# A change to a kernel

A Trainium2 kernel in Tile. Each change is traced through the code before it is run; then its result is given, and at the end why.

## The reference

~~~python
import numpy as np
import jax
import jax.numpy as jnp
def _softmax(x, axis=-1):
    return jax.nn.softmax(x, axis=axis)
def _gelu(x):
    return jax.nn.gelu(x, approximate=True)
def _silu(x):
    return jax.nn.silu(x)
def _sigmoid(x):
    return jax.nn.sigmoid(x)
def _layernorm(x, axis=-1, eps=1e-05):
    m = jnp.mean(x, axis=axis, keepdims=True)
    v = jnp.var(x, axis=axis, keepdims=True)
    return (x - m) / jnp.sqrt(v + eps)
def _scatter_add(tgt, idx, src, axis=0):
    return tgt.at[idx].add(src)
def _segment_sum(src, seg, n):
    return jax.ops.segment_sum(src, seg, n)
kernel_name = 'mk_prb_d1_jaxref_r4_b26716'
def setup_inputs(seed: int=0):
    np.random.seed(seed)
    _w = jnp.asarray
    def _L0_attn_setup():
        import jax, jax.numpy as jnp
        import numpy as np
        import math
        D_MODEL = 512
        NUM_HEADS = 16
        HEAD_DIM = D_MODEL // NUM_HEADS
        key = jax.random.key(seed)
        k_x, k_wqkv, k_bqkv, k_wo, k_bo = jax.random.split(key, 5)
        B, S = (2, 512)
        scale = 1.0 / math.sqrt(D_MODEL)
        return {'x': jax.random.normal(k_x, (B, S, D_MODEL), dtype=jnp.float32), 'w_qkv': jax.random.normal(k_wqkv, (3 * D_MODEL, D_MODEL), dtype=jnp.float32) * scale, 'b_qkv': jax.random.normal(k_bqkv, (3 * D_MODEL,), dtype=jnp.float32) * 0.01, 'w_out': jax.random.normal(k_wo, (D_MODEL, D_MODEL), dtype=jnp.float32) * scale, 'b_out': jax.random.normal(k_bo, (D_MODEL,), dtype=jnp.float32) * 0.01}
    _L0_attn_in = _L0_attn_setup()
    def _L0_ffn_setup():
        import jax, jax.numpy as jnp
        import numpy as np
        HIDDEN = 512
        INTER = 1408
        B, S = (2, 512)
        def _ternary(key, shape):
            return jax.random.randint(key, shape, -1, 2).astype(jnp.float32)
        key = jax.random.key(seed)
        ks = jax.random.split(key, 7)
        x = jax.random.normal(ks[0], (B, S, HIDDEN), dtype=jnp.float32)
        gate_w = _ternary(ks[1], (INTER, HIDDEN))
        up_w = _ternary(ks[2], (INTER, HIDDEN))
        down_w = _ternary(ks[3], (HIDDEN, INTER))
        gate_s = jax.random.uniform(ks[4], (INTER,), minval=0.01, maxval=0.1, dtype=jnp.float32)
        up_s = jax.random.uniform(ks[5], (INTER,), minval=0.01, maxval=0.1, dtype=jnp.float32)
        down_s = jax.random.uniform(ks[6], (HIDDEN,), minval=0.01, maxval=0.1, dtype=jnp.float32)
        return {'x': x, 'gate_w': gate_w, 'up_w': up_w, 'down_w': down_w, 'gate_s': gate_s, 'up_s': up_s, 'down_s': down_s}
    _L0_ffn_in = _L0_ffn_setup()
    _d = {'L0_attn_x': _L0_attn_in['x'], 'L0_attn_w_qkv': _L0_attn_in['w_qkv'], 'L0_attn_b_qkv': _L0_attn_in['b_qkv'], 'L0_attn_w_out': _L0_attn_in['w_out'], 'L0_attn_b_out': _L0_attn_in['b_out'], 'L0_ffn_gate_w': _L0_ffn_in['gate_w'], 'L0_ffn_up_w': _L0_ffn_in['up_w'], 'L0_ffn_down_w': _L0_ffn_in['down_w'], 'L0_ffn_gate_s': _L0_ffn_in['gate_s'], 'L0_ffn_up_s': _L0_ffn_in['up_s'], 'L0_ffn_down_s': _L0_ffn_in['down_s']}
    _x0 = _d['L0_attn_x']
    _d['L0_attn_x'] = jax.random.normal(jax.random.fold_in(jax.random.key(seed), 1), (16, 512, 512), dtype=_x0.dtype)
    del _x0
    return _d
def reference(L0_attn_x, L0_attn_w_qkv, L0_attn_b_qkv, L0_attn_w_out, L0_attn_b_out, L0_ffn_gate_w, L0_ffn_up_w, L0_ffn_down_w, L0_ffn_gate_s, L0_ffn_up_s, L0_ffn_down_s):
    def _L0_attn_ref(x, w_qkv, b_qkv, w_out, b_out):
        import jax, jax.numpy as jnp
        import numpy as np
        import math
        D_MODEL = 512
        NUM_HEADS = 16
        HEAD_DIM = D_MODEL // NUM_HEADS
        B, S, D = x.shape
        H, Hd = (NUM_HEADS, HEAD_DIM)
        qkv = jnp.einsum('bsd,ed->bse', x, w_qkv) + b_qkv
        qkv = qkv.reshape(B, S, 3, H, Hd)
        q = jnp.transpose(qkv[:, :, 0], (0, 2, 1, 3))
        k = jnp.transpose(qkv[:, :, 1], (0, 2, 1, 3))
        v = jnp.transpose(qkv[:, :, 2], (0, 2, 1, 3))
        scores = jnp.einsum('bhqd,bhkd->bhqk', q, k) / math.sqrt(Hd)
        causal = jnp.triu(jnp.full((S, S), -jnp.inf, dtype=scores.dtype), k=1)
        scores = scores + causal[None, None]
        attn = jax.nn.softmax(scores, axis=-1)
        out = jnp.einsum('bhqk,bhkd->bhqd', attn, v)
        out = jnp.transpose(out, (0, 2, 1, 3)).reshape(B, S, D)
        return jnp.einsum('bsd,ed->bse', out, w_out) + b_out
    def _L0_ffn_ref(x, gate_w, up_w, down_w, gate_s, up_s, down_s):
        import jax, jax.numpy as jnp
        import numpy as np
        HIDDEN = 512
        INTER = 1408
        B, S = (2, 512)
        def _ternary(key, shape):
            return jax.random.randint(key, shape, -1, 2).astype(jnp.float32)
        b, s, h = x.shape
        xf = x.reshape(b * s, h)
        g = jnp.einsum('th,ih->ti', xf, gate_w) * gate_s
        u = jnp.einsum('th,ih->ti', xf, up_w) * up_s
        hdn = jax.nn.silu(g) * u
        out = jnp.einsum('ti,hi->th', hdn, down_w) * down_s
        return out.reshape(b, s, -1)
    x = L0_attn_x
    xn = _layernorm(x, axis=-1)
    x = x + _L0_attn_ref(xn, L0_attn_w_qkv, L0_attn_b_qkv, L0_attn_w_out, L0_attn_b_out) + _L0_ffn_ref(xn, L0_ffn_gate_w, L0_ffn_up_w, L0_ffn_down_w, L0_ffn_gate_s, L0_ffn_up_s, L0_ffn_down_s)
    return x
_drawn_inputs = setup_inputs
def setup_inputs(seed=0):
    import zlib
    import numpy as np
    out = dict(_drawn_inputs(seed))
    spreads = {}
    factors = {'L0_attn_b_qkv': 8.0, 'L0_attn_b_out': 8.0}
    for name, (base, spread) in spreads.items():
        noise = np.random.default_rng([zlib.crc32(name.encode()), seed]).standard_normal(out[name].shape)
        drawn = base * np.exp(spread * noise) if base else spread * noise
        out[name] = jnp.asarray(drawn.astype(out[name].dtype))
    for name, factor in factors.items():
        out[name] = (out[name] * factor).astype(out[name].dtype)
    return out
~~~

## The kernel

This version passes the check below.

~~~python
import math
from contextlib import ExitStack
import concourse.bass as bass
import concourse.tile as tile
from concourse import mybir
from concourse.masks import make_identity
from concourse._compat import with_exitstack
F16 = mybir.dt.float16
F32 = mybir.dt.float32
I32 = mybir.dt.int32
AF = mybir.ActivationFunctionType
ALU = mybir.AluOpType
AX = mybir.AxisListType
PSUM = bass.MemoryType.PSUM
NB, S, D = 16, 512, 512
H, HD = 16, 32
I = 1408
P = 128
KC = D // P
IC = I // P
NT = S // P
NG = H // 4
EPS = 1e-5
KROW = 99
def newton_rsqrt(nc, y, v, t):
    yi = y.bitcast(I32)
    nc.vector.tensor_scalar(yi, v.bitcast(I32), 1, None, ALU.logical_shift_right)
    nc.vector.tensor_scalar(yi, yi, -1, 0x5F3759DF, ALU.mult, ALU.add)
    for _ in range(3):
        nc.vector.scalar_tensor_tensor(t, v, -0.5, y, ALU.mult, ALU.mult)
        nc.vector.tensor_tensor(t, t, y, ALU.mult)
        nc.vector.scalar_tensor_tensor(y, t, 1.5, y, ALU.add, ALU.mult)
@with_exitstack
def fast_path(ctx, tc, good, x, wqkvT, bqk, bv, woT, bo, wgT, wuT, wdT, gs, us, dsc, out):
    nc = tc.nc
    pool = lambda name, **kw: ctx.enter_context(tc.tile_pool(name=name, bufs=1, **kw))
    cp = pool("const")
    wk = pool("work")
    pp = pool("psum", space=PSUM)
    def tmp32(name, tag="tmp32", bufs=4):
        return wk.tile([P, 512], F32, tag=tag, name=name, bufs=bufs)
    def tmp16(name):
        return wk.tile([P, 512], F16, tag="tmp16", name=name, bufs=4)
    def mm(name, dt=F32):
        return pp.tile([P, 512], dt, tag="mm", name=name, bufs=3)
    ident = cp.tile([P, P], F32, name="ident")
    make_identity(nc, ident)
    ident16 = cp.tile([P, P], F16, name="ident16")
    nc.vector.tensor_copy(ident16, ident)
    sel = cp.tile([32, 4, P], F16, name="sel")
    sel16 = cp.tile([32, 16], F32, name="sel16")
    nc.vector.tensor_tensor(sel16, ident[0:32, 0:16], ident[0:32, 16:32], ALU.add)
    nc.vector.tensor_copy(
        sel.rearrange("p i (j d) -> p (i j) d", j=4), sel16.unsqueeze(2).to_broadcast([32, 16, 32])
    )
    mask = cp.tile([P, 512], mybir.dt.bfloat16, name="mask")
    nc.gpsimd.memset(mask, 0.0)
    nc.gpsimd.affine_select(
        mask[:, 384:512], mask[:, 384:512], [[-1, P]], ALU.is_ge, -1e30, base=0, channel_multiplier=1
    )
    bqk_c = cp.tile([P, 8], F32, name="bqk_c")
    bv_b = cp.tile([P, 512], F32, name="bv_b")
    bo_b = cp.tile([P, 512], F32, name="bo_b")
    ds_b = cp.tile([P, 512], F32, name="ds_b")
    gt_c = cp.tile([P, IC], F32, name="gt_c")
    gu_c = cp.tile([P, IC], F32, name="gu_c")
    flags = cp.tile([P, 48], F32, name="flags")
    vmin = cp.tile([P, NT], F32, name="vmin")
    nc.gpsimd.memset(vmin, 3e38)
    def absmax(col, src, axis=AX.X):
        nc.vector.tensor_reduce(flags[:, col : col + 1], src, axis, ALU.max, apply_absolute_value=True)
    def small_constants():
        nc.sync.dma_start(bqk_c, bqk)
        nc.sync.dma_start(bv_b, bv.partition_broadcast(P))
        gsus = tmp32("gsus", "r32", 1)
        gs_c, us_c = gsus[:, 0:IC], gsus[:, IC : 2 * IC]
        nc.sync.dma_start(gs_c, gs)
        nc.sync.dma_start(us_c, us)
        nc.sync.dma_start(bo_b, bo.partition_broadcast(P))
        nc.sync.dma_start(ds_b, dsc.partition_broadcast(P))
        nc.vector.tensor_scalar(bqk_c[:, 0:4], bqk_c[:, 0:4], 16.0 / math.sqrt(HD), None, ALU.mult)
        nc.vector.tensor_scalar(bqk_c[:, 4:8], bqk_c[:, 4:8], 8.0, None, ALU.mult)
        nc.vector.tensor_scalar(bv_b, bv_b, 32.0, None, ALU.mult)
        absmax(42, bqk_c[:, 0:4])
        absmax(43, bqk_c[:, 4:8])
        absmax(44, bv_b)
        absmax(45, gs_c)
        absmax(46, us_c)
        nc.vector.tensor_scalar(gt_c, gs_c, 2.0 ** -11, None, ALU.mult)
        nc.vector.scalar_tensor_tensor(gu_c, gs_c, 2.0 ** -17, us_c, ALU.mult, ALU.mult)
    NS = 2
    QSt = [cp.tile([P, 4, 512], F16, name=f"QS{n}") for n in range(NS)]
    KSt = [cp.tile([P, 4, 512], F16, name=f"KS{n}") for n in range(NS)]
    for n in range(NS):
        nc.gpsimd.memset(KSt[n][96:99], 2.0 ** -9)
        nc.gpsimd.memset(KSt[n][96:98], 4.0)
        nc.gpsimd.memset(KSt[n][96:97], 8192.0)
    wq_h = cp.tile([P, KC, 3 * D], F16, name="wq_h")
    wq_l = cp.tile([P, KC, 3 * D], F16, name="wq_l")
    wo_h = cp.tile([P, KC, D], F16, name="wo_h")
    wo_l = cp.tile([P, KC, D], F16, name="wo_l")
    wg = cp.tile([P, KC, I], F16, name="wg")
    wu = cp.tile([P, KC, I], F16, name="wu")
    wd = cp.tile([P, IC, D], F16, name="wd")
    stage_tags = (["tmp32"] * 4 + ["y"] * 4 + ["p32"] * 3 + ["xr"]) * 2
    stage_bufs = dict(tmp32=4, y=4, p32=3, xr=1)
    def load_split(src, h, l, name, tag):
        t = tmp32(name, tag, stage_bufs[tag])
        nc.sync.dma_start(t, src)
        nc.scalar.mul(h, t, 256.0)
        nc.vector.scalar_tensor_tensor(l, t, 256.0, h, ALU.mult, ALU.subtract)
    def load_wqkv(part):
        cols = slice(part * 512, part * 512 + 512)
        for kc in range(KC):
            load_split(
                wqkvT[kc * P : (kc + 1) * P, cols], wq_h[:, kc, cols], wq_l[:, kc, cols], f"wq_{part}_{kc}",
                stage_tags.pop(0),
            )
    def load_wo(kc):
        load_split(woT[kc * P : (kc + 1) * P, :], wo_h[:, kc, :], wo_l[:, kc, :], f"wo_{kc}", "y")
    def load_gu(c0):
        c1 = min(c0 + 512, I)
        for dst, src in ((wg, wgT), (wu, wuT)):
            nc.gpsimd.dma_start(dst[:, :, c0:c1], src[:, c0:c1].rearrange("(k p) f -> p k f", p=P))
    def load_wd(i0, i1):
        nc.gpsimd.dma_start(
            wd[:, i0:i1, :], wdT[i0 * P : i1 * P, :].rearrange("(k p) f -> p k f", p=P)
        )
    events = []
    def at(when, fn, *a):
        events.append((when, len(events), fn, a))
    def late(fn, *a):
        with tc.issue_after(last["rowmax"].ins):
            fn(*a)
    class Fill:
        def __init__(self):
            self.items, self.total = [], 0.0
        def pe(self, dur, fn, *a):
            self.items.append((dur, fn, a))
            self.total += dur
        def after(self, lag, fn, *a):
            self.items.append((None, fn, a, lag))
        def place(self, t0, length):
            t, k = t0, length / max(self.total, 1e-9)
            for it in self.items:
                if it[0] is None:
                    at(t + it[3], it[1], *it[2])
                else:
                    at(t, it[1], *it[2])
                    t += it[0] * k
    def mm_group(f, ps, ops, piece=4):
        n = len(ops)
        def run(k0, k1):
            for k in range(k0, k1):
                l, r = ops[k]()
                nc.tensor.matmul(ps(), l, r, start=(k == 0), stop=(k == n - 1))
        for k0 in range(0, n, piece):
            k1 = min(k0 + piece, n)
            f.pe(0.2135 * (k1 - k0), run, k0, k1)
    class Lazy:
        def __init__(self, make):
            self.make, self.t = make, None
        def __call__(self):
            if self.t is None:
                self.t = self.make()
            return self.t
    st = [dict() for _ in range(NB)]
    grp = {}
    last = {}
    def ln_load(b):
        s = st[b]
        s["xs"] = []
        for tb in range(NT):
            xc = wk.tile([P, 512], F32, tag="xc", name=f"xc_{b}_{tb}", bufs=4)
            nc.sync.dma_start(xc, x[b, tb * P : (tb + 1) * P, :])
            s["xs"].append(xc)
        s["mv"] = wk.tile([P, NT, 2], F32, tag="mv", name=f"mv_{b}", bufs=2)
        s["bs"] = wk.tile([P, NT, 6], F32, tag="bs", name=f"bs_{b}", bufs=1)
    def ln_stat(b, tb):
        s = st[b]
        nc.vector.bn_stats(s["bs"][:, tb, :], s["xs"][tb])
        nc.vector.bn_aggr(s["mv"][:, tb, :], s["bs"][:, tb, :])
    def ln_rstd(b):
        s = st[b]
        v, y, t = (wk.tile([P, NT], F32, tag="ln_" + n, name=f"ln_{n}_{b}", bufs=1) for n in "vyt")
        nc.vector.tensor_scalar(v, s["mv"][:, :, 1], EPS, 2.0 ** -20, ALU.add, ALU.mult)
        nc.vector.tensor_tensor(vmin, vmin, s["mv"][:, :, 1], ALU.min)
        newton_rsqrt(nc, y, v, t)
        s["rstd"] = y
    def ln_norm(b, tb):
        s = st[b]
        xc = s["xs"][tb]
        nc.vector.tensor_scalar(
            xc, xc, s["mv"][:, tb, 0:1], s["rstd"][:, tb : tb + 1], ALU.subtract, ALU.mult
        )
    def ln_tr(f, b, kc):
        s = st[b]
        ps = Lazy(lambda: mm(f"lnT_{b}_{kc}"))
        def tr():
            if kc == 0:
                s["xh"] = wk.tile([P, KC, 512], F16, tag="xh", name=f"xh_{b}", bufs=2)
                s["xl"] = wk.tile([P, KC, 512], F16, tag="xl", name=f"xl_{b}", bufs=2)
            for tb in range(NT):
                nc.tensor.transpose(
                    ps()[:, tb * P : (tb + 1) * P], s["xs"][tb][:, kc * P : (kc + 1) * P], ident
                )
        f.pe(0.45, tr)
        f.after(0.3, lambda: nc.scalar.copy(s["xh"][:, kc, :], ps()))
        f.after(1.0, lambda: nc.vector.tensor_tensor(s["xl"][:, kc, :], ps(), s["xh"][:, kc, :], ALU.subtract))
    def qk_proj(f, b, g, which):
        s = st[b]
        off = which * 512 + g * P
        nm = f"{b}_{g}_{which}"
        ps = Lazy(lambda: mm("qk_" + nm))
        t = Lazy(lambda: tmp32("qkt_" + nm))
        h = Lazy(lambda: tmp16("qkh_" + nm))
        l = Lazy(lambda: tmp16("qkl_" + nm))
        mm_group(
            f,
            ps,
            [
                (lambda w=w, xx=xx, kc=kc: (w[:, kc, off : off + P], s[xx][:, kc, :]))
                for w, xx in ((wq_h, "xh"), (wq_h, "xl"), (wq_l, "xh"))
                for kc in range(KC)
            ],
        )
        sc = 2.0 ** -14 / math.sqrt(HD) if which == 0 else 2.0 ** -15
        bias = bqk_c[:, 4 * which + g : 4 * which + g + 1]
        f.after(0.3, lambda: nc.scalar.activation(t(), ps(), AF.Identity, bias=bias, scale=sc))
        f.after(1.2, lambda: nc.vector.tensor_copy(h(), t()))
        f.after(1.8, lambda: nc.gpsimd.tensor_tensor(l(), t(), h(), ALU.subtract))
        s[("qk", g, which)] = (h, l)
    def qk_place(b, g):
        slot = (b * NG + g) % NS
        for which in (0, 1):
            h, l = st[b].pop(("qk", g, which))
            dst = (QSt if which == 0 else KSt)[slot]
            order = (h, h, l) if which == 0 else (h, l, h)
            for r, src in enumerate(order):
                nc.sync.dma_start(dst[32 * r : 32 * r + 32], src())
    def v_proj(f, b, tb):
        s = st[b]
        ps = Lazy(lambda: mm(f"v_{b}_{tb}"))
        t = Lazy(lambda: tmp32(f"vt_{b}_{tb}"))
        if tb == 0:
            s["vh"] = Lazy(lambda: wk.tile([P, NT, 512], F16, tag="vh", name=f"vh_{b}", bufs=2))
            s["vl"] = Lazy(lambda: wk.tile([P, NT, 512], F16, tag="vl", name=f"vl_{b}", bufs=2))
        mm_group(
            f,
            ps,
            [
                (lambda w=w, xx=xx, kc=kc: (s[xx][:, kc, tb * P : (tb + 1) * P], w[:, kc, 1024:1536]))
                for xx, w in (("xh", wq_h), ("xh", wq_l), ("xl", wq_h))
                for kc in range(KC)
            ],
        )
        def cast():
            nc.vector.scalar_tensor_tensor(t(), ps(), 2.0 ** -13, bv_b, ALU.mult, ALU.add)
            nc.vector.tensor_copy(s["vh"]()[:, tb, :], t())
        f.after(0.3, cast)
        f.after(
            1.5, lambda: nc.gpsimd.tensor_tensor(s["vl"]()[:, tb, :], t(), s["vh"]()[:, tb, :], ALU.subtract)
        )
    def s1_step(when, b, g, j, i):
        slot = (b * NG + g) % NS
        c = j * 4 + i
        n = (i + 1) * P
        ps = Lazy(lambda: pp.tile([P, 512], F32, tag="s1", name=f"s1_{b}_{g}_{j}_{i}", bufs=2))
        d = grp[(b, g)]
        def score():
            nc.tensor.matmul(
                ps()[:, :n],
                QSt[slot][0:96, j, i * P : (i + 1) * P],
                KSt[slot][0:96, j, 0:n],
                start=True,
                stop=True,
            )
        def rowmax():
            last["rowmax"] = nc.vector.tensor_tensor_reduce(
                ps()[:, :n], ps()[:, :n], mask[:, 512 - n :], -(2.0 ** -7), 3e38, ALU.add, ALU.min,
                d["negm"]()[:, c : c + 1],
            )
        def rowsum():
            nc.scalar.activation(
                ps()[:, :n], ps()[:, :n], AF.Exp, bias=d["negm"]()[:, c : c + 1], scale=-1.0,
                accum_out=d["den"]()[:, c : c + 1],
            )
        at(when, score)
        at(when + 0.35, rowmax)
        at(when + 0.55 + 0.15 + 0.001 * n, rowsum)
    def s1_fin(when, b, g):
        slot = (b * NG + g) % NS
        d = grp[(b, g)]
        nm = f"{b}_{g}"
        pc = Lazy(lambda: wk.tile([P, 80], F16, tag="pc", name="pc_" + nm, bufs=1))
        ps = Lazy(lambda: pp.tile([P, 512], F16, tag="s2", name="mT_" + nm, bufs=2))
        mT = Lazy(lambda: wk.tile([80, P], F16, tag="mT", name="mTs_" + nm, bufs=2))
        def pieces():
            p, negm, den = pc(), d["negm"](), d["den"]()
            r1 = wk.tile([P, 16], F32, tag="r1", name="r1_" + nm, bufs=1)
            r2 = wk.tile([P, 16], F32, tag="r2", name="r2_" + nm, bufs=1)
            rd = wk.tile([P, 16], F32, tag="rd", name="rd_" + nm, bufs=1)
            nc.vector.tensor_scalar(p[:, 32:48], negm, 2.0 ** -6, None, ALU.mult)
            nc.vector.scalar_tensor_tensor(r1, p[:, 32:48], -64.0, negm, ALU.mult, ALU.add)
            nc.vector.tensor_scalar(p[:, 48:64], r1, 32.0, None, ALU.mult)
            nc.vector.scalar_tensor_tensor(r2, p[:, 48:64], -(2.0 ** -5), r1, ALU.mult, ALU.add)
            nc.vector.tensor_scalar(p[:, 64:80], r2, 2.0 ** 16, None, ALU.mult)
            nc.vector.reciprocal(
                rd.rearrange("p (i j) -> p j i", i=4), den.rearrange("p (j i) -> p j i", i=4)
            )
            nc.vector.tensor_scalar(p[:, 0:16], rd, 512.0, None, ALU.mult)
            nc.vector.scalar_tensor_tensor(p[:, 16:32], rd, 512.0, p[:, 0:16], ALU.mult, ALU.subtract)
        def place():
            nc.vector.tensor_copy(mT(), ps()[:80, :P])
            nc.sync.dma_start(QSt[slot][96:99].rearrange("p j (i c) -> p (j i) c", i=4), mT()[32:80])
            d["rT"] = mT()[0:32]
        at(when, pieces)
        at(when + 1.2, lambda: nc.tensor.transpose(ps()[:80, :P], pc(), ident16))
        at(when + 1.5, place)
    def s2_step(when, b, g, kb, js):
        d = grp[(b, g)]
        slot = (b * NG + g) % NS
        nm = f"{b}_{g}_{kb}_{js[0]}"
        n = S - kb * P
        w = n * len(js)
        ps = Lazy(lambda: pp.tile([P, 512], F32, tag="s2", name="s2_" + nm, bufs=2))
        p32 = Lazy(lambda: tmp32("p_" + nm, "p32", 3))
        ph = Lazy(lambda: wk.tile([P, 512], F16, tag="ph", name="ph_" + nm, bufs=7))
        pl = Lazy(lambda: wk.tile([P, 512], F16, tag="pl", name="pl_" + nm, bufs=7))
        def score():
            for u, j in enumerate(js):
                nc.tensor.matmul(
                    ps()[:, u * n : (u + 1) * n],
                    KSt[slot][0:KROW, j, kb * P : (kb + 1) * P],
                    QSt[slot][0:KROW, j, kb * P : 512],
                    start=True,
                    stop=True,
                )
        def causal():
            dg = p32()[:, :w].rearrange("p (u n) -> p u n", n=n)[:, :, 0:P]
            nc.gpsimd.affine_select(
                dg, dg, [[0, len(js)], [1, P]], ALU.is_ge, 0.0, base=0, channel_multiplier=-1
            )
        at(when, score)
        at(when + 0.35, lambda: nc.scalar.activation(p32()[:, :w], ps()[:, :w], AF.Exp, scale=2.0 ** -7))
        at(when + 0.95, causal)
        at(when + 1.5, lambda: nc.scalar.mul(ph()[:, :w], p32()[:, :w], 2.0 ** 15))
        at(
            when + 2.1,
            lambda: nc.vector.scalar_tensor_tensor(
                pl()[:, :w], p32()[:, :w], 2.0 ** 15, ph()[:, :w], ALU.mult, ALU.subtract
            ),
        )
        for u, j in enumerate(js):
            d[("p", kb, j)] = tuple(
                (lambda z=z, u=u: z()[:, u * n : (u + 1) * n]) for z in (ph, pl)
            )
    def av_step(when, b, g, kb):
        d = grp[(b, g)]
        def run(ps_i, vn, pi):
            for j in range(4):
                f = g * P + j * 32
                nc.tensor.matmul(
                    d["av"]()[j * 32 : (j + 1) * 32, kb * P : 512],
                    st[b][vn]()[:, kb, f : f + 32],
                    d[("p", kb, j)][pi](),
                    start=(kb == 0 and ps_i == 0),
                    stop=(kb == 3 and ps_i == 2),
                    skip_group_check=True,
                )
        for ps_i, (vn, pi) in enumerate((("vh", 0), ("vl", 0), ("vh", 1))):
            at(when + 0.3 * ps_i, run, ps_i, vn, pi)
    def av_fin(when, b, g):
        d = grp[(b, g)]
        nm = f"{b}_{g}"
        R = Lazy(lambda: pp.tile([P, 512], F32, tag="s2", name="R_" + nm, bufs=2))
        r = Lazy(lambda: tmp32("Rs_" + nm, "r32", 1))
        oh = Lazy(lambda: wk.tile([P, 512], F16, tag="oh", name="oh_" + nm, bufs=5))
        ol = Lazy(lambda: wk.tile([P, 512], F16, tag="ol", name="ol_" + nm, bufs=5))
        def spread():
            for i in range(4):
                nc.tensor.matmul(R()[:, i * P : (i + 1) * P], sel[:, i, :], d["rT"], start=True, stop=True)
        at(when - 1.3, spread)
        at(when - 0.9, lambda: nc.scalar.copy(r(), R()))
        at(
            when + 0.3,
            lambda: nc.vector.scalar_tensor_tensor(r(), d["av"](), 2.0 ** -24, r(), ALU.mult, ALU.mult),
        )
        at(when + 1.2, lambda: nc.scalar.copy(oh(), r()))
        at(when + 1.9, lambda: nc.gpsimd.tensor_tensor(ol(), r(), oh(), ALU.subtract))
        st[b][("o", g)] = (oh, ol)
    def ffn_chunk(f, b, ic):
        s = st[b]
        nm = f"{b}_{ic}"
        pg = Lazy(lambda: mm("g_" + nm))
        pu = Lazy(lambda: mm("u_" + nm))
        t = Lazy(lambda: tmp32("ft_" + nm))
        hh = Lazy(lambda: wk.tile([P, 512], F16, tag="hh", name="hh_" + nm, bufs=11))
        hl = Lazy(lambda: wk.tile([P, 512], F16, tag="hl", name="hl_" + nm, bufs=11))
        s[("hd", ic)] = (hh, hl)
        ops = lambda w: [
            (lambda xx=xx, kc=kc: (w[:, kc, ic * P : (ic + 1) * P], s[xx][:, kc, :]))
            for kc in range(KC)
            for xx in ("xh", "xl")
        ]
        mm_group(f, pg, ops(wg))
        f.after(0.3, lambda: nc.scalar.activation(t(), pg(), AF.Tanh, scale=gt_c[:, ic : ic + 1]))
        f.after(1.1, lambda: nc.vector.scalar_tensor_tensor(t(), t(), 1.0, pg(), ALU.add, ALU.mult))
        mm_group(f, pu, ops(wu))
        f.after(
            0.3,
            lambda: nc.vector.scalar_tensor_tensor(t(), pu(), gu_c[:, ic : ic + 1], t(), ALU.mult, ALU.mult),
        )
        f.after(1.2, lambda: nc.scalar.copy(hh(), t()))
        f.after(2.0, lambda: nc.gpsimd.tensor_tensor(hl(), t(), hh(), ALU.subtract))
    def down_tile(f, b, tb):
        s = st[b]
        ps = Lazy(lambda: mm(f"dn_{b}_{tb}"))
        xr = Lazy(lambda: wk.tile([P, 512], F32, tag="xr", name=f"xr_{b}_{tb}", bufs=1))
        y = Lazy(lambda: wk.tile([P, 512], F32, tag="y", name=f"y_{b}_{tb}", bufs=4))
        s[("y", tb)] = y
        f.after(0.0, lambda: nc.sync.dma_start(xr(), x[b, tb * P : (tb + 1) * P, :]))
        f.after(2.5, lambda: nc.gpsimd.tensor_tensor(xr(), xr(), bo_b, ALU.add))
        mm_group(
            f,
            ps,
            [
                (lambda ic=ic, u=u: (s[("hd", ic)][u]()[:, tb * P : (tb + 1) * P], wd[:, ic, :]))
                for ic in range(IC)
                for u in range(2)
            ],
        )
        f.after(
            0.3, lambda: nc.vector.scalar_tensor_tensor(y(), ps(), 2.0 ** -4, ds_b, ALU.mult, ALU.mult)
        )
        f.after(1.1, lambda: nc.gpsimd.tensor_tensor(y(), y(), xr(), ALU.add))
    def out_tile(f, b, tb):
        s = st[b]
        ps = Lazy(lambda: mm(f"op_{b}_{tb}"))
        mm_group(
            f,
            ps,
            [
                (lambda g=g, u=u, w=w: (s[("o", g)][u]()[:, tb * P : (tb + 1) * P], w[:, g, :]))
                for g in range(NG)
                for u, w in ((0, wo_h), (0, wo_l), (1, wo_h))
            ],
        )
        f.after(
            0.3,
            lambda: nc.vector.scalar_tensor_tensor(
                s[("y", tb)](), ps(), 2.0 ** -13, s[("y", tb)](), ALU.mult, ALU.add
            ),
        )
        f.after(1.2, lambda: nc.sync.dma_start(out[b, tb * P : (tb + 1) * P, :], s[("y", tb)]()))
    exact_src = [
        (w, src, kc, c0, min(512, I - c0))
        for w, src in ((wg, wgT), (wu, wuT))
        for kc in range(KC)
        for c0 in (0, 512, 1024)
    ] + [(wd, wdT, ic, 0, 512) for ic in range(IC)]
    def weight_exact(k):
        w, src, a, c0, n = exact_src[k]
        t = wk.tile([P, 512], F32, tag="xr", name=f"exact_{k}", bufs=1)
        nc.sync.dma_start(t[:, :n], src[a * P : (a + 1) * P, c0 : c0 + n])
        nc.vector.scalar_tensor_tensor(
            t[:, :n], t[:, :n], 1.0, w[:, a, c0 : c0 + n], ALU.mult, ALU.not_equal,
            accum_out=flags[:, k : k + 1],
        )
    ranges = cp.tile([P, 44], F32, name="ranges")
    rng_src = [(wq_h, kc, 512 * k) for k in range(3) for kc in range(KC)]
    rng_src += [(wo_h, kc, 0) for kc in range(KC)]
    rng_cols = {38: (0, 4), 39: (4, 8), 40: (8, 12), 41: (12, 16)}
    for col, w in ((35, wg), (36, wu), (37, wd)):
        k0 = len(rng_src)
        if w is wd:
            rng_src += [(w, ic, 0) for ic in range(IC)]
        else:
            rng_src += [(w, kc, c0) for kc in range(KC) for c0 in (0, 704)]
        rng_cols[col] = (k0, len(rng_src))
    def weight_range(k):
        w, a, c0 = rng_src[k]
        n = 704 if (w is wg or w is wu) else 512
        nc.vector.tensor_reduce(
            ranges[:, k : k + 1], w[:, a, c0 : c0 + n], AX.X, ALU.max, apply_absolute_value=True
        )
    def count_good():
        for col, (k0, k1) in rng_cols.items():
            nc.vector.tensor_reduce(flags[:, col : col + 1], ranges[:, k0:k1], AX.X, ALU.max)
        nc.vector.tensor_reduce(flags[:, 47:48], vmin, AX.X, ALU.min, negate=True)
        ps = mm("flagT")
        nc.tensor.transpose(ps[:48, :P], flags, ident)
        m = cp.tile([48, 1], F32, name="flag_max")
        nc.vector.tensor_reduce(m, ps[:48, :P], AX.X, ALU.max)
        ps1 = mm("flagR")
        nc.tensor.transpose(ps1[:1, :48], m, ident[:48, :48])
        lim = tmp32("limits")[:1, :144].rearrange("o (k n) -> o k n", k=3)
        lo, hi, ok = lim[:, 0, :], lim[:, 1, :], lim[:, 2, :]
        nc.gpsimd.memset(lo, -3e38)
        nc.gpsimd.memset(lo[:, 38:42], 4.0)
        nc.gpsimd.memset(lo[:, 45:47], 2.0 ** -6)
        nc.gpsimd.memset(hi, 0.0)
        nc.gpsimd.memset(hi[:, 35:38], 1.0)
        nc.gpsimd.memset(hi[:, 38:42], 256.0)
        nc.gpsimd.memset(hi[:, 42:43], 64 * 16.0 / math.sqrt(HD))
        nc.gpsimd.memset(hi[:, 43:44], 64 * 8.0)
        nc.gpsimd.memset(hi[:, 44:45], 64 * 32.0)
        nc.gpsimd.memset(hi[:, 45:47], 0.12)
        nc.gpsimd.memset(hi[:, 47:48], -(2.0 ** -40))
        nc.vector.tensor_tensor(lo, ps1[:1, :48], lo, ALU.is_ge)
        nc.vector.tensor_tensor(hi, ps1[:1, :48], hi, ALU.is_le)
        nc.vector.tensor_tensor(ok, lo, hi, ALU.mult)
        nc.vector.tensor_reduce(lo[:, 0:1], ok, AX.X, ALU.add)
        nc.vector.tensor_copy(good, lo[:, 0:1])
    NSLOT = NB * NG
    def attention_slot(s, t0, T):
        if s + 1 < NSLOT:
            b, g = divmod(s + 1, NG)
            nm = f"{b}_{g}"
            grp[(b, g)] = dict(
                negm=Lazy(lambda: wk.tile([P, 16], F32, tag="negm", name="negm_" + nm, bufs=2)),
                den=Lazy(lambda: wk.tile([P, 16], F32, tag="den", name="den_" + nm, bufs=2)),
                av=Lazy(lambda: pp.tile([P, 512], F32, tag="av", name="av_" + nm, bufs=1)),
            )
            for k in range(16):
                s1_step(t0 + T * 0.84 * k / 16, b, g, k // 4, k % 4)
            s1_fin(t0 + T * 0.84 + 1.2, b, g)
        if s >= 0:
            b, g = divmod(s, NG)
            t = t0 + 2.0
            dt = T * 0.80 / 11
            for kb in range(4):
                per = (1, 1, 2, 4)[kb]
                for j in range(0, 4, per):
                    s2_step(t, b, g, kb, tuple(range(j, j + per)))
                    t += dt
                av_step(t - dt + 3.4, b, g, kb)
            av_fin(t - dt + 4.7, b, g)
            if s + 2 < NSLOT:
                at(t - dt + 0.6, qk_place, *divmod(s + 2, NG))
    def fillers(s):
        f = Fill()
        b, g = divmod(s, NG)
        if s + 2 < NSLOT:
            for which in (0, 1):
                qk_proj(f, *divmod(s + 2, NG), which)
        if g == 1 and b > 0:
            for tb in range(NT):
                out_tile(f, b - 1, tb)
                if b + 1 < NB:
                    ln_tr(f, b + 1, tb)
        if g == 1 and b == 0:
            for kc in range(KC):
                ln_tr(f, b + 1, kc)
        for ic in (range(2 if b == 0 else 0, 6), range(6, 8), range(8, IC), ())[g]:
            ffn_chunk(f, b, ic)
        if g == 2 and b + 1 < NB:
            for tb in range(NT):
                v_proj(f, b + 1, tb)
        if g == 3:
            for tb in range(NT):
                down_tile(f, b, tb)
        return f
    ln_load(0)
    load_wqkv(0)
    load_wqkv(1)
    small_constants()
    for tb in range(NT):
        ln_stat(0, tb)
    ln_rstd(0)
    for tb in range(NT):
        ln_norm(0, tb)
    load_wqkv(2)
    for c0 in (0, 512, 1024):
        load_gu(c0)
    for i0 in (0, 4, 8):
        load_wd(i0, min(i0 + 4, IC))
    f = Fill()
    for kc in range(KC):
        ln_tr(f, 0, kc)
    f.pe(1.5, lambda: None)
    for which in (0, 1):
        qk_proj(f, 0, 0, which)
    f.after(3.5, qk_place, 0, 0)
    f.place(0.0, f.total)
    start = f.total
    f = Fill()
    for which in (0, 1):
        qk_proj(f, 0, 1, which)
    f.after(3.5, qk_place, 0, 1)
    for tb in range(NT):
        v_proj(f, 0, tb)
    for ic in range(2):
        ffn_chunk(f, 0, ic)
    f.place(start, f.total + 2.3)
    attention_slot(-1, start + 3.7, f.total + 1.6)
    start += f.total + 5.3
    for kc in range(KC):
        at(start + 10 + 10 * kc, load_wo, kc)
    for s in range(NSLOT):
        b, g = divmod(s, NG)
        f = fillers(s)
        T = f.total + 7.4
        attention_slot(s, start, T)
        f.place(start, T)
        if g == 0 and b + 1 < NB:
            at(start, ln_load, b + 1)
            for tb in range(NT):
                at(start + 8 + 4 * tb, late, ln_stat, b + 1, tb)
            at(start + 24, late, ln_rstd, b + 1)
            for tb in range(NT):
                at(start + 26 + 2 * tb, late, ln_norm, b + 1, tb)
        if s >= 8 and s - 8 < len(rng_src):
            at(start + 0.5 * T, late, weight_range, s - 8)
        k = s - 8 - s // 4 + 2
        if s >= 8 and g < 3 and k < len(exact_src):
            at(start + 0.25 * T, late, weight_exact, k)
        if s == NSLOT - 2:
            at(start, count_good)
        start += T
    f = Fill()
    for tb in range(NT):
        out_tile(f, NB - 1, tb)
    f.place(start + 3.0, 12.0)
    events.sort(key=lambda e: e[:2])
    with tc.manual_schedule(engines={mybir.EngineType.PE}):
        for _, _, fn, a in events:
            fn(*a)
@with_exitstack
def general_path(ctx, tc, x, wqkvT, bqk, bv, woT, bo, wgT, wuT, wdT, gs, us, dsc, out):
    nc = tc.nc
    pool = lambda name, n, **kw: ctx.enter_context(tc.tile_pool(name=name, bufs=n, **kw))
    cp, wk, tp = pool("g_const", 1), pool("g_work", 1), pool("g_tmp", 2)
    pp = pool("g_psum", 2, space=PSUM)
    mm = lambda name: pp.tile([P, 512], F32, tag="mm", name=name)
    ident = cp.tile([P, P], F32, name="g_ident")
    make_identity(nc, ident)
    mask = cp.tile([P, 512], F32, name="g_mask")
    nc.gpsimd.memset(mask, 0.0)
    nc.gpsimd.affine_select(
        mask[:, 384:512], mask[:, 384:512], [[-1, P]], ALU.is_ge, -3e38, base=0, channel_multiplier=1
    )
    wq_s = cp.tile([P, KC, 3 * D], F32, name="g_wq")
    wo_s = cp.tile([P, KC, D], F32, name="g_wo")
    wg_s = cp.tile([P, KC, I], F32, name="g_wg")
    wu_s = cp.tile([P, KC, I], F32, name="g_wu")
    wd_s = cp.tile([P, IC, D], F32, name="g_wd")
    for dst, src in ((wq_s, wqkvT), (wo_s, woT), (wg_s, wgT), (wu_s, wuT), (wd_s, wdT)):
        nc.sync.dma_start(dst, src.rearrange("(k p) f -> p k f", p=P))
    b_c = cp.tile([P, 8], F32, name="g_bqk")
    gs_c = cp.tile([P, IC], F32, name="g_gs")
    us_c = cp.tile([P, IC], F32, name="g_us")
    for dst, src in ((b_c, bqk), (gs_c, gs), (us_c, us)):
        nc.sync.dma_start(dst, src)
    bv_b = cp.tile([P, 512], F32, name="g_bv")
    bo_b = cp.tile([P, 512], F32, name="g_bo")
    ds_b = cp.tile([P, 512], F32, name="g_ds")
    for dst, src in ((bv_b, bv), (bo_b, bo), (ds_b, dsc)):
        nc.sync.dma_start(dst, src.partition_broadcast(P))
    with tc.For_i(0, NB, 1) as b:
        xT = wk.tile([P, KC, 512], F32, name="g_xT")
        qk = wk.tile([P, 8, 512], F32, name="g_qk")
        v = wk.tile([P, NT, 512], F32, name="g_v")
        o = wk.tile([P, KC, 512], F32, name="g_o")
        hd = wk.tile([P, IC, 512], F32, name="g_hd")
        for tb in range(NT):
            xc = tp.tile([P, 512], F32, name=f"g_x{tb}", tag="t")
            nc.sync.dma_start(xc, x[bass.ds(b, 1), tb * P : (tb + 1) * P, :].rearrange("o p f -> (o p) f"))
            bs = tp.tile([P, 6], F32, name=f"g_bs{tb}", tag="bs")
            mv = tp.tile([P, 2], F32, name=f"g_mv{tb}", tag="mv")
            r = tp.tile([P, 3], F32, name=f"g_r{tb}", tag="r")
            nc.vector.bn_stats(bs, xc)
            nc.vector.bn_aggr(mv, bs)
            nc.vector.tensor_scalar(r[:, 0:1], mv[:, 1:2], EPS, None, ALU.add)
            newton_rsqrt(nc, r[:, 1:2], r[:, 0:1], r[:, 2:3])
            nc.vector.tensor_scalar(xc, xc, mv[:, 0:1], r[:, 1:2], ALU.subtract, ALU.mult)
            ps = mm(f"g_tr{tb}")
            for kc in range(KC):
                nc.tensor.transpose(ps[:, kc * P : (kc + 1) * P], xc[:, kc * P : (kc + 1) * P], ident)
            nc.scalar.copy(
                xT[:, :, tb * P : (tb + 1) * P], ps.rearrange("p (k n) -> p k n", k=KC)
            )
        for c in range(8):
            ps = mm(f"g_qk{c}")
            for kc in range(KC):
                nc.tensor.matmul(
                    ps, wq_s[:, kc, c * P : (c + 1) * P], xT[:, kc, :], start=(kc == 0), stop=(kc == KC - 1)
                )
            nc.scalar.activation(qk[:, c, :], ps, AF.Identity, bias=b_c[:, c : c + 1])
        for tb in range(NT):
            ps = mm(f"g_v{tb}")
            for kc in range(KC):
                nc.tensor.matmul(
                    ps,
                    xT[:, kc, tb * P : (tb + 1) * P],
                    wq_s[:, kc, 2 * D : 3 * D],
                    start=(kc == 0),
                    stop=(kc == KC - 1),
                )
            nc.vector.tensor_tensor(v[:, tb, :], ps, bv_b, ALU.add)
        for c in range(KC):
            av = pp.tile([P, 512], F32, tag="av", name=f"g_av{c}")
            for j in range(4):
                rows = slice(32 * j, 32 * j + 32)
                for i in range(NT):
                    n = (i + 1) * P
                    tag = f"{c}_{j}_{i}"
                    ps = mm(f"g_s{tag}")
                    nc.tensor.matmul(
                        ps[:, :n],
                        qk[rows, c, i * P : (i + 1) * P],
                        qk[rows, 4 + c, 0:n],
                        start=True,
                        stop=True,
                        tile_position=(32 * j, 0),
                    )
                    sc = tp.tile([P, 512], F32, tag="t", name=f"g_sc{tag}")
                    m = tp.tile([P, 2], F32, tag="m", name=f"g_m{tag}")
                    nc.vector.scalar_tensor_tensor(
                        sc[:, :n], ps[:, :n], 1.0 / math.sqrt(HD), mask[:, 512 - n :], ALU.mult, ALU.add
                    )
                    nc.vector.tensor_reduce(m[:, 0:1], sc[:, :n], AX.X, ALU.max, negate=True)
                    nc.scalar.activation(
                        sc[:, :n], sc[:, :n], AF.Exp, bias=m[:, 0:1], accum_out=m[:, 1:2]
                    )
                    nc.vector.reciprocal(m[:, 1:2], m[:, 1:2])
                    nc.vector.tensor_scalar(sc[:, :n], sc[:, :n], m[:, 1:2], None, ALU.mult)
                    pt = mm(f"g_pt{tag}")
                    for kb in range(i + 1):
                        nc.tensor.transpose(
                            pt[:, kb * P : (kb + 1) * P], sc[:, kb * P : (kb + 1) * P], ident
                        )
                    pT = tp.tile([P, 512], F32, tag="pT", name=f"g_pT{tag}")
                    nc.scalar.copy(pT[:, :n], pt[:, :n])
                    for kb in range(i + 1):
                        nc.tensor.matmul(
                            av[rows, i * P : (i + 1) * P],
                            v[:, kb, c * P + 32 * j : c * P + 32 * j + 32],
                            pT[:, kb * P : (kb + 1) * P],
                            start=(kb == 0),
                            stop=(kb == i),
                            skip_group_check=True,
                        )
            nc.vector.tensor_copy(o[:, c, :], av)
        for ic in range(IC):
            pss = []
            for nm, w in (("g", wg_s), ("u", wu_s)):
                ps = mm(f"g_f{nm}{ic}")
                for kc in range(KC):
                    nc.tensor.matmul(
                        ps, w[:, kc, ic * P : (ic + 1) * P], xT[:, kc, :], start=(kc == 0), stop=(kc == KC - 1)
                    )
                pss.append(ps)
            t = tp.tile([P, 512], F32, tag="t", name=f"g_t{ic}")
            e = tp.tile([P, 512], F32, tag="pT", name=f"g_e{ic}")
            nc.vector.tensor_scalar(t, pss[0], gs_c[:, ic : ic + 1], 0.5, ALU.mult, ALU.mult)
            nc.scalar.activation(e, t, AF.Tanh)
            nc.vector.scalar_tensor_tensor(t, e, 1.0, t, ALU.add, ALU.mult)
            nc.vector.scalar_tensor_tensor(hd[:, ic, :], pss[1], us_c[:, ic : ic + 1], t, ALU.mult, ALU.mult)
        for tb in range(NT):
            tok = slice(tb * P, (tb + 1) * P)
            ps = mm(f"g_dn{tb}")
            for ic in range(IC):
                nc.tensor.matmul(ps, hd[:, ic, tok], wd_s[:, ic, :], start=(ic == 0), stop=(ic == IC - 1))
            po = mm(f"g_op{tb}")
            for kc in range(KC):
                nc.tensor.matmul(po, o[:, kc, tok], wo_s[:, kc, :], start=(kc == 0), stop=(kc == KC - 1))
            y = tp.tile([P, 512], F32, tag="t", name=f"g_y{tb}")
            xr = tp.tile([P, 512], F32, tag="pT", name=f"g_xr{tb}")
            nc.sync.dma_start(xr, x[bass.ds(b, 1), tok, :].rearrange("o p f -> (o p) f"))
            nc.vector.tensor_tensor(xr, xr, bo_b, ALU.add)
            nc.vector.tensor_tensor(xr, po, xr, ALU.add)
            nc.vector.tensor_tensor(y, ps, ds_b, ALU.mult)
            nc.vector.tensor_tensor(y, y, xr, ALU.add)
            nc.sync.dma_start(out[bass.ds(b, 1), tok, :].rearrange("o p f -> (o p) f"), y)
def _program(tc, a, out):
    nc = tc.nc
    pick = lambda q, bq: (a["x"], a[q], a[bq]) + tuple(
        a[k] for k in ("bv", "woT", "bo", "wgT", "wuT", "wdT", "gs", "us", "dsc")
    )
    with tc.tile_pool(name="flag", bufs=1) as fp:
        good = fp.tile([1, 1], I32, name="good")
        fast_path(tc, good, *pick("wqkvP", "bqkP"), out)
        n = nc.values_load(good, min_val=0, max_val=48)
        with tc.If(n < 48):
            general_path(tc, *pick("wqkvT", "bqk"), out)
def kernel(**inputs):
    import numpy as np
    import concourse.bacc as bacc
    from concourse.bass_utils import run_bass_kernel_spmd
    a = {k.split("_", 1)[1]: np.asarray(v) for k, v in inputs.items()}
    def perm(w):
        qk = w[:1024].reshape(8, 4, 32, -1).swapaxes(1, 2).reshape(1024, -1)
        return np.concatenate([qk, w[1024:].reshape(512, -1)], 0)
    bq = a["attn_b_qkv"]
    feeds = [
        ("x", a["attn_x"]),
        ("wqkvP", perm(a["attn_w_qkv"]).T),
        ("wqkvT", a["attn_w_qkv"].T),
        ("bqkP", perm(bq)[:1024].reshape(8, 128).T),
        ("bqk", bq[:1024].reshape(8, 128).T),
        ("bv", bq[1024:]),
        ("woT", a["attn_w_out"].T),
        ("bo", a["attn_b_out"]),
        ("wgT", a["ffn_gate_w"].T),
        ("wuT", a["ffn_up_w"].T),
        ("wdT", a["ffn_down_w"].T),
        ("gs", a["ffn_gate_s"].reshape(IC, P).T),
        ("us", a["ffn_up_s"].reshape(IC, P).T),
        ("dsc", a["ffn_down_s"]),
    ]
    nc = bacc.Bacc("TRN2", target_bir_lowering=False, num_devices=1)
    arrays, aps = {}, []
    for (name, v) in feeds:
        v = np.ascontiguousarray(v)
        arrays["in_" + name] = v
        aps.append(nc.dram_tensor("in_" + name, v.shape, mybir.dt.from_np(v.dtype), kind="ExternalInput").ap())
    o = nc.dram_tensor("out_0", (NB, S, D), F32, kind="ExternalOutput").ap()
    with tile.TileContext(nc, schedule_with_timeline_sim=True) as tc:
        _program(tc, dict(zip((n for n, _ in feeds), aps)), o)
    r = run_bass_kernel_spmd(nc, [arrays], core_ids=[0])
    return r.results[0]["out_0"]
~~~

## The check

Each version is built for the chip and then run in the instruction-level simulator with its race detector on. The run must end, and the outputs must be finite and agree with the reference within bounds. A version can fail by a data race, a semaphore race, a deadlock, NaN or inf, wrong values, a read of memory that it has not written, or a refusal by the build. The simulator fills memory that was never written with NaN and refuses most reads of bytes that still belong to an earlier tile. Tile gives a tile its slot at its first write; tiles of one tag take their slots in the order in which the code first writes them, while other ready work may be reordered; a deadlock over slots is found when the kernel is built.

## Change 1, to the kernel above

~~~diff
--- before.py
+++ after.py
@@ -148,14 +148,15 @@
                 else:
                     at(t, it[1], *it[2])
                     t += it[0] * k
-    def mm_group(f, ps, ops, piece=4):
+    def mm_group(f, ps, ops, piece=4, first=0, last=None):
         n = len(ops)
         def run(k0, k1):
             for k in range(k0, k1):
                 l, r = ops[k]()
                 nc.tensor.matmul(ps(), l, r, start=(k == 0), stop=(k == n - 1))
-        for k0 in range(0, n, piece):
-            k1 = min(k0 + piece, n)
+        last = n if last is None else last
+        for k0 in range(first, last, piece):
+            k1 = min(k0 + piece, last)
             f.pe(0.2135 * (k1 - k0), run, k0, k1)
     class Lazy:
         def __init__(self, make):
@@ -419,8 +420,8 @@
         xr = Lazy(lambda: wk.tile([P, 512], F32, tag="xr", name=f"xr_{b}_{tb}", bufs=1))
         y = Lazy(lambda: wk.tile([P, 512], F32, tag="y", name=f"y_{b}_{tb}", bufs=4))
         s[("y", tb)] = y
-        f.after(0.0, lambda: nc.sync.dma_start(xr(), x[b, tb * P : (tb + 1) * P, :]))
-        f.after(2.5, lambda: nc.gpsimd.tensor_tensor(xr(), xr(), bo_b, ALU.add))
+        f.after(3.2, lambda: nc.sync.dma_start(xr(), x[b, tb * P : (tb + 1) * P, :]))
+        f.after(5.8, lambda: nc.gpsimd.tensor_tensor(xr(), xr(), bo_b, ALU.add))
         mm_group(
             f,
             ps,
@@ -433,26 +434,30 @@
         f.after(
             0.3, lambda: nc.vector.scalar_tensor_tensor(y(), ps(), 2.0 ** -4, ds_b, ALU.mult, ALU.mult)
         )
-        f.after(1.1, lambda: nc.gpsimd.tensor_tensor(y(), y(), xr(), ALU.add))
-    def out_tile(f, b, tb):
-        s = st[b]
-        ps = Lazy(lambda: mm(f"op_{b}_{tb}"))
-        mm_group(
-            f,
-            ps,
-            [
-                (lambda g=g, u=u, w=w: (s[("o", g)][u]()[:, tb * P : (tb + 1) * P], w[:, g, :]))
-                for g in range(NG)
-                for u, w in ((0, wo_h), (0, wo_l), (1, wo_h))
-            ],
-        )
-        f.after(
-            0.3,
-            lambda: nc.vector.scalar_tensor_tensor(
-                s[("y", tb)](), ps(), 2.0 ** -13, s[("y", tb)](), ALU.mult, ALU.add
-            ),
-        )
-        f.after(1.2, lambda: nc.sync.dma_start(out[b, tb * P : (tb + 1) * P, :], s[("y", tb)]()))
+        f.after(1.3, lambda: nc.gpsimd.tensor_tensor(y(), y(), xr(), ALU.add))
+    def out_tile(f, b, tb, tag="mm", upto=NG):
+        s = st[b]
+        bufs = 3 if tag == "mm" else 2
+        ps = Lazy(lambda: pp.tile([P, 512], F32, tag=tag, name=f"op_{b}_{tb}", bufs=bufs))
+        ops = [
+            (lambda g=g, u=u, w=w: (s[("o", g)][u]()[:, tb * P : (tb + 1) * P], w[:, g, :]))
+            for g in range(NG)
+            for u, w in ((0, wo_h), (0, wo_l), (1, wo_h))
+        ]
+        def finish(f):
+            if upto < NG:
+                mm_group(f, ps, ops, first=3 * upto)
+            f.after(
+                0.3,
+                lambda: nc.vector.scalar_tensor_tensor(
+                    s[("y", tb)](), ps(), 2.0 ** -13, s[("y", tb)](), ALU.mult, ALU.add
+                ),
+            )
+            f.after(1.2, lambda: nc.sync.dma_start(out[b, tb * P : (tb + 1) * P, :], s[("y", tb)]()))
+        mm_group(f, ps, ops, last=3 * upto)
+        if upto < NG:
+            return finish
+        finish(f)
     exact_src = [
         (w, src, kc, c0, min(512, I - c0))
         for w, src in ((wg, wgT), (wu, wuT))
@@ -523,21 +528,21 @@
                 av=Lazy(lambda: pp.tile([P, 512], F32, tag="av", name="av_" + nm, bufs=1)),
             )
             for k in range(16):
-                s1_step(t0 + T * 0.84 * k / 16, b, g, k // 4, k % 4)
-            s1_fin(t0 + T * 0.84 + 1.2, b, g)
+                s1_step(t0 + T * 0.81 * k / 16, b, g, k // 4, k % 4)
+            s1_fin(t0 + T * 0.81 + 1.43, b, g)
         if s >= 0:
             b, g = divmod(s, NG)
-            t = t0 + 2.0
-            dt = T * 0.80 / 11
+            t = t0 + 1.75
+            dt = T * 0.73 / 11
             for kb in range(4):
                 per = (1, 1, 2, 4)[kb]
                 for j in range(0, 4, per):
                     s2_step(t, b, g, kb, tuple(range(j, j + per)))
                     t += dt
-                av_step(t - dt + 3.4, b, g, kb)
-            av_fin(t - dt + 4.7, b, g)
+                av_step(t - dt + 4.62, b, g, kb)
+            av_fin(t - dt + 4.62 + 1.93, b, g)
             if s + 2 < NSLOT:
-                at(t - dt + 0.6, qk_place, *divmod(s + 2, NG))
+                at(t - dt + 0.59, qk_place, *divmod(s + 2, NG))
     def fillers(s):
         f = Fill()
         b, g = divmod(s, NG)
@@ -552,7 +557,8 @@
         if g == 1 and b == 0:
             for kc in range(KC):
                 ln_tr(f, b + 1, kc)
-        for ic in (range(2 if b == 0 else 0, 6), range(6, 8), range(8, IC), ())[g]:
+        cuts = (3, 6, 8, IC, IC) if b == 0 else (0, 6, 8, IC, IC) if b + 1 < NB else (0, 5, 6, IC, IC)
+        for ic in range(cuts[g], cuts[g + 1]):
             ffn_chunk(f, b, ic)
         if g == 2 and b + 1 < NB:
             for tb in range(NT):
@@ -560,7 +566,11 @@
         if g == 3:
             for tb in range(NT):
                 down_tile(f, b, tb)
+            if b == NB - 1:
+                for tb in range(NT):
+                    ends.append(out_tile(f, b, tb, "s1" if tb < 2 else "mm", NG - 1))
         return f
+    ends = []
     ln_load(0)
     load_wqkv(0)
     load_wqkv(1)
@@ -590,10 +600,10 @@
     f.after(3.5, qk_place, 0, 1)
     for tb in range(NT):
         v_proj(f, 0, tb)
-    for ic in range(2):
+    for ic in range(3):
         ffn_chunk(f, 0, ic)
     f.place(start, f.total + 2.3)
-    attention_slot(-1, start + 3.7, f.total + 1.6)
+    attention_slot(-1, start + 8.0, f.total - 2.0)
     start += f.total + 5.3
     for kc in range(KC):
         at(start + 10 + 10 * kc, load_wo, kc)
@@ -606,10 +616,10 @@
         if g == 0 and b + 1 < NB:
             at(start, ln_load, b + 1)
             for tb in range(NT):
-                at(start + 8 + 4 * tb, late, ln_stat, b + 1, tb)
-            at(start + 24, late, ln_rstd, b + 1)
+                at(start + T * (0.24 + 0.12 * tb), late, ln_stat, b + 1, tb)
+            at(start + T * 0.73, late, ln_rstd, b + 1)
             for tb in range(NT):
-                at(start + 26 + 2 * tb, late, ln_norm, b + 1, tb)
+                at(start + T * (0.79 + 0.06 * tb), late, ln_norm, b + 1, tb)
         if s >= 8 and s - 8 < len(rng_src):
             at(start + 0.5 * T, late, weight_range, s - 8)
         k = s - 8 - s // 4 + 2
@@ -619,11 +629,11 @@
             at(start, count_good)
         start += T
     f = Fill()
-    for tb in range(NT):
-        out_tile(f, NB - 1, tb)
-    f.place(start + 3.0, 12.0)
+    for fn in ends:
+        fn(f)
+    f.place(start + 3.0, f.total)
     events.sort(key=lambda e: e[:2])
-    with tc.manual_schedule(engines={mybir.EngineType.PE}):
+    with tc.manual_schedule(engines={mybir.EngineType.PE, mybir.EngineType.SP}):
         for _, _, fn, a in events:
             fn(*a)
 @with_exitstack
~~~

### Trace

1. The diff, in order.
   - `mm_group` gains `first` and `last`, so part of an accumulation chain can be issued.
   - `down_tile` moves the `xr` load from lag 0.0 to 3.2, its `bo_b` add from 2.5 to 5.8, and the `y` add from 1.1 to 1.3. Tag "xr" has one slot.
   - `out_tile` takes a PSUM tag and `upto`, and may return `finish`. Tags "mm" (3 banks) and "s1" (2 banks).
   - `attention_slot` moves the score, `av`, final and `qk_place` times. Tags s1, s2, av, ph, pl, mT, oh, ol; buffers `QSt` and `KSt`.
   - `cuts` redistributes the FFN chunks, and the prologue does three.
   - `ends` splits the last batch's output projection.
   - LayerNorm times become fractions of `T`.
   - `manual_schedule` now covers SP as well as PE.

2. Does the parameter `last` damage the dict `last` used by `rowmax` and `late`? It is local to `mm_group`, and `run` uses only `n`, `ops` and `ps`. The dict is untouched. `start=(k == 0)` and `stop=(k == n - 1)` still use the full `n`=12. With `upto`=3 the first part runs k=0..8 and `finish` runs 9..11, each index once.

3. SP now issues in event order. Can a load wait for a slot whose release needs a later SP transfer? The tight case is "xr". A down tile is 22 matmuls, 4.697 units, stretched by k = T/total > 1. Its load is at t+3.2, the `bo_b` add at t+5.8, and the `y` add at t+4.697k+1.3, at least 5.997. So the add of `bo_b` is written before the read of `xr`. The next load is at t+4.697k+3.2, which is 1.9 after the old tile's last reader. `weight_exact` shares the tag, but runs only in g<3 at 0.25T; the last `y` add of a g=3 slot falls at about 1.3 into the next slot. No inversion remains on this tag.

4. Other SP transfers. `ln_load` fills four "xc" slots at the start of g=0, and their old readers ran in `ln_tr` during the previous batch's g=1. For batch 1 they ran in the prologue. `load_wo` uses "y" at +10 to +40 after slot 0 starts; slots 0 and 1 alone last about 22.8 and 21.2, so all four precede the first down tile in slot 3. Output stores of batch b are in (b+1,1), before `y` is reused in (b+1,3). Every SP source is produced earlier in the event list.

5. `qk_place(s+2)` overwrites buffer s%2 at 1.75+0.6636T+0.59. The last score of group s is 0.59 earlier. The first scores of the new group come two slot starts ahead of its use as s2, with s1 in the next slot, so both sides are in order. The four "tmp16" tiles are read by this placement before the next projection writes. The prologue is the tight case: total is 5.12+10.25+10.25=25.6 and length 27.9, k=1.09. The first `h` of group 1 is written at 2.562*1.09+1.2=3.99, while `qk_place(0,0)` is at 3.5. It closes by 0.49.

6. Slot -1: scores now begin at start+8.0, after `qk_place(0,0)`. With T=23.6, its `place` is at 8+19.1+1.43+1.5=30.0; slot 0 begins at 30.9 and first reads rows 96:99 at 32.7. Those rows are therefore written first.

7. Could ph or pl (7 slots) deadlock with the later `av_step`? Step 7 writes `ph` at 7dt+1.5 while step 0's `ph` is last read at 3dt+4.92; this needs dt > 0.855. For `pl`, 7dt+2.1 against 3dt+5.22 needs dt > 0.78. The shortest slot is (0,1): 5.12+1.8+6.83=13.8, T=21.2, dt=1.41. Both hold. In slot 62, T is about 24.5 and dt 1.63. Across slots the margin is larger. "p32" with three slots needs 3dt+0.35 > 2.1, also true.

8. PSUM tags at T=21.2. "s1" steps are 1.07 apart and each tile lives at most 1.21, so two banks suffice. In "s2", the last score is at 15.8, mT at 19.8 to 20.1, R at 21.1 to 21.5, and the next score at 22.95. At T near 30, mT and R overlap, needing exactly two banks. "av" is last read at 22.7; the next write is past 27. Banks total 3+2+2+1=8.

9. `oh` and `ol` have five slots. `oh` of (b+1,1) reuses that of (b,0). In batch 15, slot 61 has total 18.8, T=26.2, k=1.39; `out_tile` of batch 14 ends at 21.4 and the new `oh` is written at 26.9. For ordinary batches the figures are 21.9 and 30.3. In order.

10. Chunks: b=0 gives 0..2 in the prologue, then 3..5, 6..7, 8..10. Middle batches give 0..5, 6..7, 8..10; batch 15 gives 0..4, 5, 6..10. Every `("hd", ic)` exists before g=3, within 11 slots. `xh` still serves through g=2.

11. Last batch, slot 63: no s1 steps run, as s+1=64 fails, so both "s1" banks are free after slot 62. Tiles 0 and 1 take them, tiles 2 and 3 take "mm" after the down tiles. Four open groups lie in four separate banks. The Trainium skill's PSUM page says a first-flag matmul clears bits only in its own bank's written quadrants, so the waiting groups keep theirs. The first nine operands need groups 0 to 2. Group 3's `ol` is written at 0.6636*33.9+10.2=32.7; `finish` begins at 36.9. No new "mm" tile is needed meanwhile.

12. `count_good` at slot 62: flagR may reuse u61, read by VectorE at +0.3, later in the list. That reader needs only earlier matmuls and `t`, and VectorE and SP are not made to wait on flagR for it. No cycle forms.

13. LayerNorm: stats at 0.24T to 0.60T, rstd at 0.73T, norm at 0.79T to 0.97T, transposes in the next slot. Producers precede consumers, including `rowmax` for `late`.

14. No fault follows from these counts. The riskiest change is ordered SP issue with the single "xr" slot, closed by lag 3.2 against 1.3. What remains uncertain is the builder's handling of SP under manual order; the printed order gives no cycle. The forecast is a pass.

Verdict before the run: it passes the check (chance of passing: 84 in 100).

### Result

The version passed the check.

## Why change 1 passed

A near version gave wrong values:

~~~text
output 0 (16, 512, 512): relative error 9.771e-02 (under 2e-2 is asked for); farthest at (1, 465, 321): -0.5176120400428772 for -8.663789749145508
~~~

From that version to this one:

~~~diff
--- before.py
+++ after.py
@@ -421,6 +421,6 @@
         y = Lazy(lambda: wk.tile([P, 512], F32, tag="y", name=f"y_{b}_{tb}", bufs=4))
         s[("y", tb)] = y
-        f.after(0.0, lambda: nc.sync.dma_start(xr(), x[b, tb * P : (tb + 1) * P, :]))
-        f.after(2.5, lambda: nc.gpsimd.tensor_tensor(xr(), xr(), bo_b, ALU.add))
+        f.after(3.2, lambda: nc.sync.dma_start(xr(), x[b, tb * P : (tb + 1) * P, :]))
+        f.after(5.8, lambda: nc.gpsimd.tensor_tensor(xr(), xr(), bo_b, ALU.add))
         mm_group(
             f,
@@ -435,5 +435,5 @@
             0.3, lambda: nc.vector.scalar_tensor_tensor(y(), ps(), 2.0 ** -4, ds_b, ALU.mult, ALU.mult)
         )
-        f.after(1.1, lambda: nc.gpsimd.tensor_tensor(y(), y(), xr(), ALU.add))
+        f.after(1.3, lambda: nc.gpsimd.tensor_tensor(y(), y(), xr(), ALU.add))
     def out_tile(f, b, tb, tag="mm", upto=NG):
         s = st[b]
@@ -529,10 +529,10 @@
             )
             for k in range(16):
-                s1_step(t0 + T * 0.84 * k / 16, b, g, k // 4, k % 4)
-            s1_fin(t0 + T * 0.84 + 1.2, b, g)
+                s1_step(t0 + T * 0.81 * k / 16, b, g, k // 4, k % 4)
+            s1_fin(t0 + T * 0.81 + 1.43, b, g)
         if s >= 0:
             b, g = divmod(s, NG)
-            t = t0 + 2.0
-            dt = T * 0.80 / 11
+            t = t0 + 1.75
+            dt = T * 0.73 / 11
             for kb in range(4):
                 per = (1, 1, 2, 4)[kb]
@@ -540,8 +540,8 @@
                     s2_step(t, b, g, kb, tuple(range(j, j + per)))
                     t += dt
-                av_step(t - dt + 3.4, b, g, kb)
-            av_fin(t - dt + 4.7, b, g)
+                av_step(t - dt + 4.62, b, g, kb)
+            av_fin(t - dt + 4.62 + 1.93, b, g)
             if s + 2 < NSLOT:
-                at(t - dt + 0.6, qk_place, *divmod(s + 2, NG))
+                at(t - dt + 0.59, qk_place, *divmod(s + 2, NG))
     def fillers(s):
         f = Fill()
@@ -617,8 +617,8 @@
             at(start, ln_load, b + 1)
             for tb in range(NT):
-                at(start + 8 + 4 * tb, late, ln_stat, b + 1, tb)
-            at(start + 24, late, ln_rstd, b + 1)
+                at(start + T * (0.24 + 0.12 * tb), late, ln_stat, b + 1, tb)
+            at(start + T * 0.73, late, ln_rstd, b + 1)
             for tb in range(NT):
-                at(start + 26 + 2 * tb, late, ln_norm, b + 1, tb)
+                at(start + T * (0.79 + 0.06 * tb), late, ln_norm, b + 1, tb)
         if s >= 8 and s - 8 < len(rng_src):
             at(start + 0.5 * T, late, weight_range, s - 8)
~~~

The weakest place is batch 1's LayerNorm. Slot 0 shrinks: `cuts` gives it chunks 3 to 5, so its total is 5.12+10.25=15.37 and T=22.8. Slot 1 has total 13.76 and T=21.2, so its pieces stretch by 1.54. Its first `ln_tr` comes at 22.8+5.12*1.54=30.7, the second at about 31.3, the third at 32.0.

The near version kept `at(start + 26 + 2 * tb, late, ln_norm, b + 1, tb)`, which puts tb=3 at 32. Transposes kc=0 and kc=1 therefore read `s["xs"][3]` before it was normalised. Tile orders accesses as the code emits them, so this is a clean read-before-write with finite values. The raw tile also lacks the factor 1024 that `2.0 ** -20` puts into `rstd`, so those features nearly vanish. The message's worst point, batch 1 and token 465, lies in tokens 384 to 511, which is tb=3.

The line `at(start + T * (0.79 + 0.06 * tb), late, ln_norm, b + 1, tb)` ends at 0.97T=22.1, inside slot 0. In the original kernel slot 0 had four chunks and T=26.2, which put the first transpose at 34.1, after 32. The rule, that emission order fixes which value is read, comes from the code and from how Tile tracks accesses.

On a chip. No chip run of this version is shown, and a pass in the simulator leaves that open.

The trace in hindsight. The forecast was right. Step 13 decided it: norms end at 0.97T and transposes follow in the next slot. It did not work out that fixed times would have failed in the shortened slot 0, and step 14 ranked the "xr" slot as riskiest, while the near run failed in batch 1's LayerNorm.

Step 5 is false in one phrase: "two slot starts ahead of its use as s2". Group s+2 is placed in slot s, scored for s1 in slot s+1 and used as s2 in slot s+2, so its first scores are one slot start ahead.

The result settles step 14's doubt about SP under manual order, and step 12's finding of no cycle around flagR, for the build and simulator.

To carry over. When work is moved between slots whose lengths set event times, recompute every event with a fixed offset in the shortened slot and check that in-place writers are still emitted before the next slot's readers.
